# A change to a kernel

A Trainium2 kernel in raw Bass. Each change is traced through the code before it is run; then its result is given, and at the end why.

## The inputs

From the reference program:

~~~python
kernel_name = 'mk_decoder_postln_d1_seqx_r4_7d43ac'
~~~

The reference program's inputs, by name, type and shape:

~~~text
x: float32 [32, 256, 256]
ctx_1024: float32 [32, 256, 256]
mask_BxSxS2_bf0: bool [32, 256, 256]
L0_attn_lmlg: float32 [256]
L0_attn_theta: float32 [256]
L0_attn_last_conv_init: float32 [256]
L0_xattn_Wq: float32 [256, 256]
L0_xattn_bq: float32 [256]
L0_xattn_Wk: float32 [256, 256]
L0_xattn_bk: float32 [256]
L0_xattn_Wv: float32 [256, 256]
L0_xattn_bv: float32 [256]
L0_xattn_ln_g: float32 [256]
L0_xattn_ln_b: float32 [256]
L0_ffn_scale: float32 [256]
L0_ffn_centroids: float32 [8, 256]
L0_ffn_up_w: float32 [8, 256, 1024]
L0_ffn_down_w: float32 [8, 512, 256]
~~~

## The kernel

This version passes the check below. Parts that the changes do not touch are left out, as marked.

~~~python
import numpy as np
import concourse.bass as bass
from concourse import mybir
from contextlib import ExitStack
F32 = mybir.dt.float32
F32R = mybir.dt.float32r
BF16 = mybir.dt.bfloat16
U32 = mybir.dt.uint32
I32 = mybir.dt.int32
ALU = mybir.AluOpType
ACT = mybir.ActivationFunctionType
AX = mybir.AxisListType
P = 128
SEQ, TOK, C = 32, 256, 256
NCH = C // P
NTC = TOK // P
H = 16
DH = C // H
HPC = H // NCH
E, HID = 8, 512
HCH = HID // P
UPW, DNW = NCH * 2 * HID, HCH * C
LN_EPS, RMS_EPS = 1e-5, 1e-6
ROWW = C + 2
CAP = SEQ * TOK + P
PAD = E * CAP
NTILES = SEQ * TOK // P + E - 1
SETUP_DVE = 23
CENT_SQ = 20
PICK = 6
SLOT = 6
PARAMS = 11
BIAS = 18
UP_STEPS = 26
UP_PARTS = 4
HI_AT = {(SEQ - 3, 14): (0,), (SEQ - 2, 4): (1,), (SEQ - 2, 8): (4,), (SEQ - 1, 1): (2,), (SEQ - 1, 6): (3,)}
LO_AT = {(SEQ - 2, 3): (0,), (SEQ - 2, 10): (1,), (SEQ - 1, 3): (4,), (SEQ - 1, 8): (2,), (SEQ - 1, 13): (3,)}
PIECES = (0, 1, 4, 2, 3, 5, 6, 7)
EARLY = 12
LEAD = 13
UNROLL = 8
NOID = 1 << 20
STACK = 3 * DH
AUG = STACK + 1
TWO_PI_A = 6.28125
TWO_PI_B = float(np.float32(2 * np.pi - TWO_PI_A))
TWO_PI_C = float(np.float32(2 * np.pi - TWO_PI_A - TWO_PI_B))
ROUND = 1.5 * 2 ** 23
class Item:
    def __init__(self, i, k):
        self.i, self.k = i, k
        self.runtime = not isinstance(i, int)
    def __add__(self, d):
        return Item(self.i, self.k + d)
    def __sub__(self, d):
        return Item(self.i, self.k - d)
    def mod(self, m):
        return self.k % m
    def times(self, c, j=0):
        return self.i * (UNROLL * c) + (self.k * c + j) if self.runtime else self.k * c + j
    def uses(self, m):
        return self.i * (UNROLL // m) + (self.k // m + 1) if self.runtime else self.k // m + 1
    def edge(self):
        return not 5 <= self.k < SEQ - 3
    def within(self, lo, hi):
        return self.runtime or lo <= self.k < hi
def build(nc, x, ctx_in, lmlg, theta, last_conv, Wq, bq, Wk, bk, Wv, bv, ln_g, ln_b, ffn_scale, centroids, up_w, down_w, out):
    stack = ExitStack()
    with stack:
        def sb(name, shape, dt=F32):
            return stack.enter_context(nc.sbuf_tensor(name, shape, dt))
        def bank(name, scope=stack):
            return scope.enter_context(nc.psum_tensor(name, [P, 512], F32))
        def sem(name):
            return stack.enter_context(nc.semaphore(name))
        q_dram = nc.dram_tensor("q_pieces", (2, NCH, 2, P, TOK), F32)
        k_dram = nc.dram_tensor("k_pieces", (2, NCH, 2, P, TOK), F32)
        buckets = nc.dram_tensor("buckets", (PAD + P, ROWW), F32)
# ... lines 79 to 95 left out
        def sb1(name, shape, dt=F32):
            return phase1.enter_context(nc.sbuf_tensor(name, shape, dt))
# ... lines 98 to 104 left out
        k32 = sb1("k32", [P, NCH, TOK])
        q_hi = sb1("q_hi", [P, NCH, TOK], F32R)
        q_lo = sb1("q_lo", [P, NCH, TOK], F32R)
        k_hi = sb1("k_hi", [P, NCH, TOK], F32R)
        k_lo = sb1("k_lo", [P, NCH, TOK], F32R)
# ... lines 110 to 113 left out
        VW = DH + 1
        q_st0 = sb1("q_st0", [P, HPC, TOK], F32R)
        k_st0 = sb1("k_st0", [P, HPC, TOK], F32R)
        q_st1 = sb1("q_st1", [P, HPC, TOK], F32R)
        k_st1 = sb1("k_st1", [P, HPC, TOK], F32R)
        q_st, k_st = [q_st0, q_st1], [k_st0, k_st1]
        probs = sb1("probs", [P, 8, NTC, TOK])
        v_aug = sb1("v_aug", [P, 4, NTC, H * VW + 32 - VW])
# ... lines 122 to 143 left out
        before = sb1("before", [P, P], BF16)
# ... lines 145 to 148 left out
        neg_max = sb1("neg_max_sb", [P, 2, NTC, H])
        nm_row = sb1("nm_row", [HPC, TOK], F32R)
        lm_t, th_t, turns, angle, angle2 = (probs[:, k, 0, :] for k in range(5))
        trig = probs[:, 5]
# ... lines 153 to 179 left out
        def sb2(name, shape, dt=F32):
            return stack.enter_context(nc.sbuf_tensor(name, shape, dt))
# ... lines 182 to 185 left out
        names = """angles_in past_in params fill setup_pool setup_dve setup_act setup_pe pads ups ident_ok
            x_in0 x_in1 ctx_in0 ctx_in1 conv u_ok ln1 rstd1 x1_ok x1T_pe x1T_ok ctT_pe ctT_ok
            q_pe q_ok k_pe k_ok q_cut k_cut v_pe v_ok q_out0 q_out1 k_out0 k_out1 stack0 stack1 s_pe max_ok
            negT neg_ok neg_in0 neg_in1 t_pe exp_ok pv o_ev x_pe o_ok qn_pe qn_ok oq_ok lnx rstdx
            x1b_ok y_ok ln2 rstd2 x2_ok rms xw_ok offset nx_ok xnT_pe xnT_ok dist_pe pick rank_pe slot_ok
            id_ok scat0 scat1 pool_waits sp_waits dve_waits"""
        s = {n: sem(n) for n in names.split()}
        x_in, ctx_in_s, q_out, k_out, stack_in = ([s[a + "0"], s[a + "1"]] for a in ("x_in", "ctx_in", "q_out", "k_out", "stack"))
        neg_in, scat = [s["neg_in0"], s["neg_in1"]], [s["scat0"], s["scat1"]]
        def wait(eng, name, item, per=1, j=None):
            if not item.runtime and item.k >= SEQ:
                item, j = Item(0, SEQ - 1), per
            wait_value(eng, name, item.times(per, per if j is None else j))
        def wait_value(eng, name, v):
            sm = s[name] if isinstance(name, str) else name
            if isinstance(v, int):
                if v > 0:
                    eng.wait_ge(sm, v)
            else:
                eng.wait_ge(sm, v)
                after_register_wait(eng)
        def wait_ring(eng, sm, item, ring, per):
            if not item.runtime:
                while item.k >= SEQ:
                    item = item - ring
            wait_value(eng, sm, item.uses(ring) * per)
        def after_register_wait(eng):
            if eng.engine in (mybir.EngineType.Pool, mybir.EngineType.SP):
                eng.sem_inc(s["pool_waits" if eng.engine == mybir.EngineType.Pool else "sp_waits"], 1)
        def steps(eng, body, end=SEQ):
            for n in range(-2, end):
                body(Item(0, n))
        def active(item):
            return item.within(0, SEQ)
        x_v = x.rearrange("n (c p) d -> p (n c) d", p=P)
        c_v = ctx_in.rearrange("n (c p) d -> p (n c) d", p=P)
        def bcast(v):
            return v.rearrange("(a n) -> a n", a=1).to_broadcast([P, C])
        def experts():
            RING = 4
            MAIN = NTILES - EARLY
# ... lines 227 to 236 left out
            picked = sb2("picked", [1, MAIN, E])
            old = HPC * TOK + 8 * NTC * TOK + 4 * NTC * (H * VW + 32 - VW)
            sb2("beside_x1", [P, old - RING * ROWW - 2 * C - 4 * NCH * P - 2 * HID - 2 * HCH * P - 2 * C - 2 * DNW - 2 * MAIN * E])
            count = sb2("count", [1, E])
# ... lines 241 to 258 left out
            def const_wait(eng):
                if eng.engine in (mybir.EngineType.Pool, mybir.EngineType.SP):
                    eng.sem_inc(z["pool_waits" if eng.engine == mybir.EngineType.Pool else "sp_waits"], 1)
            def wait_value(eng, name, v):
                sm = z[name] if isinstance(name, str) else name
                if isinstance(v, int):
                    if v > 0:
                        eng.wait_ge(sm, v)
                else:
                    eng.wait_ge(sm, v)
                    const_wait(eng)
            def wait(eng, name, item, per=1, j=None):
                wait_value(eng, name, item.times(per, per if j is None else j))
            def wait_ring(eng, sm, item, ring, per):
                wait_value(eng, sm, item.uses(ring) * per)
            def steps(eng, body):
                loops = (NTILES - 2 - LEAD) // UNROLL
                for n in range(-2, LEAD):
                    body(Item(0, n))
                with eng.Fori(0, loops) as i:
                    for k in range(UNROLL):
                        body(Item(i, LEAD + k))
                for n in range(LEAD + UNROLL * loops, NTILES + 2):
                    body(Item(0, n))
            def is_step(t, k):
                return not t.runtime and t.k == k
            def active(item):
                return item.within(0, NTILES)
            def sync(sp):
                def tails(part):
                    sp.wait_ge(z["table"], 2)
                    for e in (2 * part, 2 * part + 1):
                        r = sp.value_load(tail_row[0:1, e:e + 1], min_val=0, max_val=PAD - P)
                        sp.dma_start(buckets[bass.ds(r, P), :], pad_row[:, :]).then_inc(z["tails"], 16)
                def load_down(d):
                    wait(sp, "y_pe", d - 2)
                    r = sp.value_load(tile_dn[0:1, bass.ds(d.times(1), 1)], min_val=0, max_val=(E - 1) * HCH)
                    sp.dma_start(dn_sb[:, d.mod(2)].rearrange("p (o n) -> p o n", o=HCH), dn_v[:, bass.ds(r, HCH), :]).then_inc(dn_in[d.mod(2)], 16)
                def step(t):
# ... lines 298 to 315 left out
                    for part in range(E // 2):
                        if is_step(n, 8 + part):
                            tails(part)
                sp.wait_ge(s["t_pe"], H * SEQ)
                sp.wait_ge(z["early"], EARLY_TABLE)
                for p in range(2):
# ... lines 322 to 364 left out
                def up(ps, xT, off):
                    terms = [(w, src, c) for c in range(NCH) for w, src in ((0, up_hi), (0, up_sb), (1, up_hi))]
                    for k, (w, src, c) in enumerate(terms):
                        last = t_.matmul(ps[:, :], xT[:, w, c * P:(c + 1) * P], src[:, bass.ds(off + c * 2 * HID, HID)],
                                         start=(k == 0), stop=(k == len(terms) - 1))
                    return last
# ... lines 371 to 411 left out
                def setup(ins):
                    done[0] += 1
                    ins.then_inc(z["early"], 1)
                    dve.wait_ge(z["early"], done[0])
# ... lines 416 to 442 left out
                def setup(ins):
                    done[0] += 1
                    ins.then_inc(z["table"], 1)
                    dve.wait_ge(z["table"], done[0])
# ... lines 447 to 513 left out
        with nc.Block() as block:
            @block.sync
            def _(sp):
                def load_x(item):
                    if not active(item):
                        return
                    p = item.mod(2)
                    wait(sp, "u_ok", item - 2)
                    sp.dma_start(xt[:, p], x_v[:, bass.ds(item.times(NTC), NTC), :]).then_inc(x_in[p], 16)
                def load_context(item):
                    if not active(item):
                        return
                    p = item.mod(2)
                    wait(sp, "ctT_pe", item - 2)
                    sp.dma_start(ct[:, p], c_v[:, bass.ds(item.times(NTC), NTC), :]).then_inc(ctx_in_s[p], 16)
                def send_neg(item, half):
                    if not active(item):
                        return
                    p = item.mod(2)
                    wait(sp, "neg_ok", item, 2, half + 1)
                    sp.dma_start(q_st[half][64 * p + STACK:64 * p + AUG, :, :].bitcast(F32),
                                 nm_row[:, :].bitcast(F32)).then_inc(neg_in[half], 16)
                def write_piece(item, dram, w, piece, out):
                    if active(item):
                        sp.dma_start(dram[item.mod(2), :, w].rearrange("o p t -> p o t"), piece[:, :, :].bitcast(F32))\
                            .then_inc(out[item.mod(2)], 16)
                def read_stack(item, half, st, dram, out, once, twice):
                    if not active(item):
                        return
                    p = item.mod(2)
                    b = 64 * p
                    wait_ring(sp, out[p], item, 2, 32)
                    wait(sp, "t_pe", item - 2, H, HPC * (half + 1))
                    pieces = dram[p, half].rearrange("w (c h) t -> (w c) h t", h=HPC)
                    sp.dma_start(st[half][b + once:b + once + DH, :, :].bitcast(F32), pieces[0:DH]).then_inc(stack_in[half], 16)
                    sp.dma_start(st[half][b + twice:b + twice + 2 * DH, :, :].bitcast(F32), pieces).then_inc(stack_in[half], 16)
                def read_q(item, half):
                    read_stack(item, half, q_st, q_dram, q_out, 0, DH)
                def read_k(item, half):
                    if item.k == 0:
                        sp.wait_ge(s["fill"], 3)
                    read_stack(item, half, k_st, k_dram, k_out, 2 * DH, 0)
                for dst, src in ((lm_t, lmlg), (th_t, theta)):
                    sp.dma_start(dst, bcast(src)).then_inc(s["angles_in"], 16)
                for c in range(NTC):
                    sp.dma_start(state[:, 0, c, :], bcast(last_conv)).then_inc(s["past_in"], 16)
                load_x(Item(0, 0))
                load_context(Item(0, 0))
                load_context(Item(0, 1))
                for dst, src in ((wq_sb, Wq), (wk_sb, Wk), (wv_sb, Wv)):
                    sp.dma_start(dst[:, :, :], src.rearrange("(o p) c -> p o c", p=P)).then_inc(s["params"], 16)
                for dst, src in ((bq_sb, bq), (bk_sb, bk), (scale_col, ffn_scale)):
                    sp.dma_start(dst[:, :], src.rearrange("(o p) -> p o", p=P), allow_slow_non_contiguous=True).then_inc(s["params"], 16)
                for dst, src in ((g_bc[:, :], ln_g), (b_bc[:, :], ln_b), (scale_bc[:, :], ffn_scale)):
                    sp.dma_start(dst, bcast(src)).then_inc(s["params"], 16)
                sp.dma_start(bv_bc, bcast(bv)).then_inc(s["params"], 16)
                sp.dma_start(cent, centroids).then_inc(s["params"], 16)
                def write_keys(item):
                    if active(item):
                        wait(sp, "k_ok", item, 4, 2)
                    write_piece(item, k_dram, 0, k_hi, k_out)
                    if active(item):
                        wait(sp, "k_cut", item)
                    write_piece(item, k_dram, 1, k_lo, k_out)
                def ups(k):
                    for part in range(k * E * UP_PARTS // UP_STEPS, (k + 1) * E * UP_PARTS // UP_STEPS):
                        e, n = part // UP_PARTS, UPW // UP_PARTS
                        row, col = divmod(part % UP_PARTS * n, 2 * HID)
                        at = part * n
                        sp.dma_start(up_sb[:, at:at + n].bitcast(F32), up_w[e, row * P:(row + 1) * P, col:col + n]).then_inc(s["ups"], 16)
                def step(t):
                    nxt, kv = t + 1, t + 2
                    load_x(t + 3)
                    load_context(t + 4)
                    send_neg(t - 1, 1)
                    if t.k == -2:
                        write_keys(kv)
                    if active(nxt):
                        for half in range(2):
                            wait(sp, stack_in[half], nxt - 2, 64)
                        wait(sp, "q_ok", nxt, 4, 2)
                    write_piece(nxt, q_dram, 0, q_hi, q_out)
                    read_k(nxt, 0)
                    if active(nxt):
                        wait(sp, "q_cut", nxt)
                    write_piece(nxt, q_dram, 1, q_lo, q_out)
                    read_q(nxt, 0)
                    if t.k > -2:
                        write_keys(kv)
                    send_neg(t, 0)
                    if 0 <= t.k < UP_STEPS:
                        ups(t.k)
                    read_q(nxt, 1)
                    read_k(nxt, 1)
                steps(sp, step, SEQ + 1)
                sync2(sp)
            @block.gpsimd
            def _(pool):
                g = nc.gpsimd
                g.memset(ones_bf[:, :], 1.0).then_inc(s["setup_pool"], 1)
                g.memset(ident[:, :], 0.0).then_inc(s["ident_ok"], 1)
                pool.wait_ge(s["ident_ok"], 1)
# ... lines 616 to 644 left out
                def conv_products(item):
                    if not active(item):
                        return
                    wait(pool, "conv", item - 1, 5)
                    if item.k == 1:
                        wait(pool, "x1_ok", item - 1, 2)
                    g.tensor_tensor(by_re[:, :, :, :], state[:, 0].unsqueeze(1).to_broadcast(both), pair_b, ALU.mult).then_inc(s["conv"], 1)
                def conv_real(item):
                    if not active(item):
                        return
                    wait(pool, "conv", item, 5, 1)
                    wait(pool, "u_ok", item - 1)
                    g.tensor_tensor(state[:, 0], by_re[:, 1], state[:, 1], ALU.subtract).then_inc(s["conv"], 1)
                def conv_imag(item, j):
                    if not active(item):
                        return
                    if j == 0:
                        wait(pool, "conv", item, 5, 2)
                        g.tensor_tensor(state[:, 1], state[:, 1], re_b, ALU.mult).then_inc(s["conv"], 1)
                    else:
                        wait(pool, "conv", item, 5, 3)
                        g.tensor_tensor(state[:, 1], state[:, 1], by_re[:, 0], ALU.add).then_inc(s["conv"], 1)
                def conv_input(item):
                    if not active(item):
                        return
                    wait_ring(pool, x_in[item.mod(2)], item, 2, 16)
                    wait(pool, "conv", item, 5, 4)
                    g.tensor_tensor(state[:, 0], state[:, 0], xt[:, item.mod(2)], ALU.add).then_inc(s["conv"], 1)
                def rstd(item, ready, per, mv, rs, done):
                    if not active(item):
                        return
                    wait(pool, ready, item, per)
                    g.tensor_scalar(rs[:, 0], mv[:, :, 1], LN_EPS, None, ALU.add).then_inc(s[done], 1)
                    wait(pool, done, item, 2, 1)
                    g.tensor_tensor(rs[:, 1], rs[:, 0], neg_half[:, :].to_broadcast([P, NTC]), ALU.pow).then_inc(s[done], 1)
# ... lines 680 to 692 left out
                def weigh(item):
                    if not active(item):
                        return
                    wait(pool, "x2_ok", item, 2)
                    wait(pool, "nx_ok", item - 1, 2)
                    g.tensor_tensor(xw[:, :, :], row[:, item.mod(2), :, 0:C], scale_bc[:, :].unsqueeze(1).to_broadcast([P, NTC, C]),
                                    ALU.mult).then_inc(s["xw_ok"], 1)
                def scatter(item):
                    if not active(item):
                        return
                    p = item.mod(2)
                    wait(pool, "slot_ok", item, SLOT)
                    wait(pool, "id_ok", item)
                    wait(pool, "rms", item, 4)
                    for c in range(NTC):
                        g.indirect_dma_start(out=buckets[:, :], out_offset=bass.IndirectOffsetOnAxis(ap=slot[:, p, c:c + 1], axis=0),
                                             in_=row[:, p, c, :], in_offset=None, bounds_check=PAD - 1,
                                             oob_is_err=False).then_inc(scat[p], 16)
                def offset(item):
                    if not active(item):
                        return
                    wait(pool, "nx_ok", item, 2)
                    wait(pool, "pick", item - 1, PICK, 2)
                    g.tensor_tensor(dist[:, 0], cent_norm[:, :].unsqueeze(1).to_broadcast([P, NTC, E]),
                                    nx[:, :].unsqueeze(2).to_broadcast([P, NTC, E]), ALU.add).then_inc(s["offset"], 1)
                def cut(item, src, hi, lo, ready, done, out):
                    if not active(item):
                        return
                    wait(pool, ready, item, 4)
                    wait_ring(pool, out[(item - 1).mod(2)], item - 1, 2, 32)
                    g.tensor_tensor(lo[:, :, :], src, hi[:, :, :].bitcast(F32), ALU.subtract).then_inc(s[done], 1)
                def add_bias(a):
                    if not active(a):
                        return
                    wait(pool, "x1_ok", a, 2)
                    wait(pool, "x1T_pe", a)
                    g.tensor_tensor(x1[:, a.mod(4)], x1[:, a.mod(4)], b_bc[:, :].unsqueeze(1).to_broadcast([P, NTC, C]),
                                    ALU.add).then_inc(s["x1b_ok"], 1)
                def root_x(a):
                    rstd(a, "lnx", 4, mvx, rsx, "rstdx")
                def root_2(a):
                    rstd(a, "ln2", 4, mv2, rs2, "rstd2")
                def step(t):
                    n, a, b = t + 1, t - 2, t - 3
                    first = t.k < 0
                    if first:
# ... lines 739 to 742 left out
                    if n.k > 0:
                        cut(n, q32[:, :, :], q_hi, q_lo, "q_ok", "q_cut", q_out)
                    offset(b)
                    conv_real(t + 3)
# ... lines 747 to 784 left out
            def _(act):
# ... lines 786 to 795 left out
                a_.activation(trig[:, 1], angle2, ACT.Sin).then_inc(s["setup_act"], 1)
                for half in range(2):
                    a_.activation(k_st[half][:, :, :].rearrange("p h t -> p (h t)"),
                                  ones_bf[:, 0:1].to_broadcast([P, HPC * TOK]), ACT.Copy).then_inc(s["fill"], 1)
                def neg_round(item, half, b):
                    wait(act, "negT", item, 2, half + 1)
                    wait_value(act, neg_in[1 - half], item.times(16, 16 * half))
                    a_.activation(nm_row[:, :], M_ps[b][0:HPC, 0:TOK], ACT.Copy).then_inc(s["neg_ok"], 1)
                def upper(e):
                    if e == 0:
                        act.wait_ge(s["ups"], 16 * E * UP_PARTS)
                        act.wait_ge(s["u_ok"], SEQ)
                        act.wait_ge(s["conv"], 5 * SEQ)
                    if e == 1:
                        act.wait_ge(s["ctT_pe"], SEQ)
                    if e == 2:
                        act.wait_ge(s["q_pe"], 2 * SEQ)
                        act.wait_ge(s["v_pe"], 2 * SEQ)
                        act.wait_ge(s["qn_pe"], SEQ)
                        act.wait_ge(s["q_cut"], SEQ)
                        act.wait_ge(s["k_cut"], SEQ)
                    if e == 3:
                        for p in range(2):
                            act.wait_ge(q_out[p], 32 * SEQ // 2)
                            act.wait_ge(k_out[p], 32 * SEQ // 2)
                    if e == 4:
                        act.wait_ge(s["x1_ok"], 2 * SEQ)
                    if e == 5:
                        act.wait_ge(s["t_pe"], H * SEQ - HPC)
                    if e == 7:
                        act.wait_ge(s["t_pe"], H * SEQ)
                    at = slice(e * UPW, (e + 1) * UPW)
                    a_.activation(up_hi[:, at], up_sb[:, at].bitcast(F32), ACT.Copy).then_inc(z["up_hi"], 1)
                def copy_sums(item, pair):
                    wait(act, "pv", item, 4, 2 * pair + 2)
                    if pair == 0:
                        wait(act, "x_pe", item - 1, 2)
                    a_.activation(oT[:, 2 * pair:2 * pair + 2, :].rearrange("p g t -> p (g t)"), O_ps[:, :], ACT.Copy).then_inc(s["o_ev"], 1)
                def copy_context(item):
                    if not active(item):
                        return
                    wait(act, "ctT_pe", item)
                    wait(act, "v_pe", item - 1, 2)
                    a_.activation(ctT[:, :, :].rearrange("p o t -> p (o t)"), M_ps[0][:, :], ACT.Copy).then_inc(s["ctT_ok"], 1)
                def copy_values(item):
                    if not active(item):
                        return
                    wait(act, "v_pe", item, 2)
                    wait(act, "pv", item - 4, 4)
                    a_.activation(v_aug[:, item.mod(4), :, 0:H * VW].rearrange("p k (h w) -> p k h w", w=VW)[:, :, :, 0:DH],
                                  M_ps[1][:, :].rearrange("p (k h w) -> p k h w", k=NTC, w=DH), ACT.Relu).then_inc(s["v_ok"], 1)
                def exponentials(prv, h):
                    if not active(prv):
                        return
                    wait(act, "t_pe", prv, H, h + 1)
                    if h % 4 == 0:
                        used = prv.times(4, h // 4 - 1) if h >= 8 else (prv - 1).times(4, h // 4 + 3)
                        wait_value(act, "pv", used)
                    a_.activation(probs[:, h % 8].rearrange("p k t -> p (k t)"), T_ps[h % 2][:, :], ACT.Exp,
                                  scale=DH ** -0.5).then_inc(s["exp_ok"], 1)
                def copy_rows(b, at):
                    if not active(b):
                        return
                    wait(act, "xnT_pe", b)
                    wait(act, "dist_pe", b - 1)
                    a_.activation(xnT[:, :, :].rearrange("p o t -> p (o t)"), M_ps[at][:, :], ACT.Copy).then_inc(s["xnT_ok"], 1)
                def squares(b):
                    if not active(b):
                        return
                    wait(act, "xw_ok", b)
                    wait(act, "rms", b, 4)
                    wait(act, "offset", b - 1)
                    for c in range(NTC):
                        if c:
                            wait(act, "nx_ok", b, 2, 1)
                        a_.activation(junk[:, :], xw[:, c], ACT.Square, scale=row[:, b.mod(2), c, C:C + 1],
                                      accum_out=nx[:, c:c + 1]).then_inc(s["nx_ok"], 1)
# ... lines 873 to 893 left out
                def between(t):
                    i, j, k = last3
                    if is_step(t, 0):
                        copy_rows(j, 2)
                        squares(j)
                    if is_step(t, 2):
                        squares(k)
                        copy_rows(k, 0)
                def step(t):
                    prv, n, kv, a, b = t - 1, t + 1, t + 2, t - 2, t - 3
                    for h in range(H):
# ... lines 905 to 919 left out
                            copy_context(kv + 1)
                        if h == 4 and t.k == -1:
                            copy_values(kv - 1)
                            copy_context(kv)
                        if h == 1 and active(prv):
                            neg_round(prv, 1, 2)
                        if h == 9 and active(t):
                            neg_round(t, 0, 0)
                        if h == 2 and active(a):
                            copy_sums(a, 1)
                        if h == 3:
                            if active(n):
                                wait(act, "q_pe", n, 2)
                                wait(act, "qn_pe", n - 1)
                                wait_ring(act, q_out[(n - 1).mod(2)], n - 1, 2, 32)
                                for dst in (q_hi, q32):
                                    for c in range(NCH):
                                        a_.activation(dst[:, c], M_ps[0][:, c * TOK:(c + 1) * TOK], ACT.Relu,
                                                      bias=bq_sb[:, c:c + 1]).then_inc(s["q_ok"], 1)
                        if h == 7 and active(kv):
                            wait(act, "k_pe", kv, 2)
                            wait(act, "k_cut", kv - 1)
                            wait_ring(act, k_out[(kv - 1).mod(2)], kv - 1, 2, 32)
                            for dst in (k_hi, k32):
                                for c in range(NCH):
                                    a_.activation(dst[:, c], M_ps[1][:, c * TOK:(c + 1) * TOK], ACT.Relu,
                                                  bias=bk_sb[:, c:c + 1]).then_inc(s["k_ok"], 1)
                        if h == 3:
                            copy_rows(b, 2)
                        if h == 13 and t.k != -2:
                            copy_values(kv)
# ... lines 951 to 960 left out
            def _(pe):
                t_ = nc.tensor
                pe.wait_ge(s["ident_ok"], 2)
                def centroid_flip():
                    wait(pe, "qn_ok", Item(0, 0))
                    for c in range(NCH):
                        last = t_.transpose(M_ps[2][:, c * E:(c + 1) * E], cent[:, c * P:(c + 1) * P], ident[0:E, 0:E])
                    last.then_inc(s["setup_pe"], 1)
                def centroid_norms():
                    pe.wait_ge(s["setup_dve"], CENT_SQ)
                    for c in range(NCH):
                        last = t_.matmul(M_ps[2][:, 64:64 + E], ones_r[:, :].bitcast(F32), cent_sq[:, c, :], start=(c == 0), stop=(c == NCH - 1))
                    last.then_inc(s["setup_pe"], 1)
                def flip(dst, src):
                    for oc in range(NCH):
                        for tc in range(NTC):
                            last = t_.transpose(dst[:, oc * TOK + tc * P:oc * TOK + (tc + 1) * P], src[:, tc, oc * P:(oc + 1) * P], ident[:, :])
                    return last
                def neg_flip(item, half, b):
                    wait(pe, "max_ok", item, H, HPC * (half + 1))
                    for c in range(NTC):
                        last = t_.transpose(M_ps[b][0:HPC, c * P:(c + 1) * P], neg_max[:, item.mod(2), c, half * HPC:(half + 1) * HPC], ident[:, :])
                    last.then_inc(s["negT"], 1)
                def weighted_sum(item, grp):
                    wait(pe, "exp_ok", item, H, 4 * grp + 4)
                    if grp == 0:
                        wait(pe, "v_ok", item)
                    wait_value(pe, "o_ev", item.times(2, grp // 2))
                    for kc in range(NTC):
                        for j in range(4):
                            h = 4 * grp + j
                            last = t_.matmul(O_ps[32 * j:32 * j + 32, (grp % 2) * TOK:(grp % 2 + 1) * TOK],
                                             v_aug[:, item.mod(4), kc, h * VW:h * VW + 32], probs[:, h % 8, kc, :],
                                             start=(kc == 0), stop=(kc == NTC - 1))
                    last.then_inc(s["pv"], 1)
                def project(dst, w, xT, oc):
                    for ic in range(NCH):
                        last = t_.matmul(dst[:, oc * TOK:(oc + 1) * TOK], w[:, ic, oc * P:(oc + 1) * P], xT[:, ic, :],
                                         start=(ic == 0), stop=(ic == NCH - 1))
                    return last
# ... lines 1001 to 1012 left out
                                         start=False, stop=(c == NTC - 1 and ic == NCH - 1))
                    last.then_inc(s["v_pe"], 1)
                def flip_context(item):
                    if not active(item):
                        return
                    wait_ring(pe, ctx_in_s[item.mod(2)], item, 2, 16)
                    wait(pe, "neg_ok", item - 3, 2, 1)
                    if (item - 3).edge():
                        wait(pe, "q_ok", item - 2, 4)
                        wait(pe, "o_ok", item - 5, 4)
                    flip(M_ps[0], ct[:, item.mod(2)]).then_inc(s["ctT_pe"], 1)
                def scores(cur, h):
                    if not active(cur):
                        return
                    if h % HPC == 0:
                        wait(pe, stack_in[h // HPC], cur, 64)
                    wait_value(pe, "max_ok", cur.times(H, h - 1))
                    base = 64 * cur.mod(2)
                    for c in range(NTC):
                        last = t_.matmul(S_ps[h % 2][:, c * TOK:(c + 1) * TOK], q_st[h // HPC][base:base + STACK, h % HPC, c * P:(c + 1) * P],
                                         k_st[h // HPC][base:base + STACK, h % HPC, :], start=True, stop=True)
                    last.then_inc(s["s_pe"], 1)
                def transposed_scores(prv, h):
                    if not active(prv):
                        return
                    if h % HPC == 0:
                        wait(pe, neg_in[h // HPC], prv, 16)
                    wait_value(pe, "exp_ok", prv.times(H, h - 1))
                    base = 64 * prv.mod(2)
                    for c in range(NTC):
                        last = t_.matmul(T_ps[h % 2][:, c * TOK:(c + 1) * TOK], k_st[h // HPC][base:base + AUG, h % HPC, c * P:(c + 1) * P],
                                         q_st[h // HPC][base:base + AUG, h % HPC, :], start=True, stop=True)
                    last.then_inc(s["t_pe"], 1)
                def flip_sums(a, c):
                    for g4 in range(H // 4):
                        last = t_.transpose(M_ps[1 - c][:, g4 * P:(g4 + 1) * P], oT[:, g4, c * P:(c + 1) * P], ident[:, :])
                    last.then_inc(s["x_pe"], 1)
                def distances(b):
                    wait(pe, "xnT_ok", b)
                    for c in range(NTC):
                        for oc in range(NCH):
                            last = t_.matmul(M_ps[2][:, c * E:(c + 1) * E], xnT[:, oc, c * P:(c + 1) * P], centT[:, oc, :],
                                             start=(oc == 0), stop=(oc == NCH - 1))
                    last.then_inc(s["dist_pe"], 1)
                def ranks(b):
                    wait(pe, "pick", b, PICK)
                    r0, r1, tot = 64, 64 + E, 64 + 2 * E
                    t_.matmul(M_ps[2][:, r0:r0 + E], before[:, :], onehot_bf[:, 0, :], start=True, stop=True)
                    t_.matmul(M_ps[2][:, r1:r1 + E], before[:, :], onehot_bf[:, 1, :], start=True, stop=False)
                    t_.matmul(M_ps[2][:, r1:r1 + E], ones_bf[:, :], onehot_bf[:, 0, :], start=False, stop=True)
                    t_.matmul(M_ps[2][:, tot:tot + E], ones_bf[:, :], onehot_bf[:, 0, :], start=True, stop=False)
                    t_.matmul(M_ps[2][:, tot:tot + E], ones_bf[:, :], onehot_bf[:, 1, :], start=False, stop=True)\
                        .then_inc(s["rank_pe"], 1)
                def flip_rows(b, at):
                    wait(pe, "x2_ok", b, 2)
                    flip(M_ps[at], row[:, b.mod(2)]).then_inc(s["xnT_pe"], 1)
                def keep_busy(n, ps):
                    for _ in range(n):
                        t_.matmul(ps[:, 0:P], ident[:, :], ident[:, :], start=True, stop=True)
                def drain():
                    i, j, k = last3
                    def pair(h):
                        transposed_scores(k, h)
                        transposed_scores(k, h + 1)
# ... lines 1077 to 1129 left out
                def step(t):
                    cur, prv, n, kv, a, b = t, t - 1, t + 1, t + 2, t - 2, t - 3
                    for h in range(H):
                        if t.k == -1 and h == 4:
# ... lines 1134 to 1144 left out
                        if h % 2 == 0:
                            for head in (h, h + 1):
                                scores(cur, head)
                                transposed_scores(prv, head)
                        if h == 0 and t.k == -2:
# ... lines 1150 to 1160 left out
                        if h == 2 and kv.k == 0:
                            pe.wait_ge(s["params"], PARAMS * 16)
                            pe.wait_ge(s["setup_pool"], 12)
                        if h == 3 and cur.k == 0:
                            centroid_flip()
                        if h == 9 and cur.k == 0:
                            centroid_norms()
                        if h in (2, 3) and active(n):
# ... lines 1169 to 1194 left out
                        if h == 4 and t.k == -1:
                            for half in range(NTC):
                                values(kv - 1, half)
                            wait(pe, "q_ok", n, 4)
                            flip_context(kv)
# ... lines 1200 to 1209 left out
                        if h == 9:
                            if active(cur):
                                wait(pe, "o_ok", a, 4)
                                if t.edge():
                                    wait(pe, "q_ok", n, 4)
                                    wait(pe, "ctT_ok", kv)
                                neg_flip(cur, 0, 0)
                        if h in (11, 12) and t.k != -2:
                            values(kv, h - 11)
# ... lines 1219 to 1239 left out
            def _(dve):
                v = nc.vector
                done = [0]
                def setup(ins):
                    done[0] += 1
                    ins.then_inc(s["setup_dve"], 1)
                    dve.wait_ge(s["setup_dve"], done[0])
# ... lines 1247 to 1275 left out
                def bias_pieces():
                    dve.wait_ge(s["params"], PARAMS * 16)
                    for k in range(3):
                        at = slice(32 * k, 32 * k + 1)
                        setup(v.tensor_copy(bv_cut[at, :].rearrange("p (c d) -> p c d", c=NTC), bv_bc[at, :].unsqueeze(1).to_broadcast([1, NTC, C])))
                        if k < 2:
                            setup(v.tensor_copy(bv_bf, bv_bc))
                            setup(v.tensor_tensor(bv_bc, bv_bc, bv_bf, ALU.subtract))
                    assert done[0] == BIAS
                def centroids_scaled():
                    dve.wait_ge(s["setup_pe"], 1)
                    ctv = centT[:, :, :].rearrange("p o e -> p (o e)")
                    setup(v.tensor_scalar(ctv, M_ps[2][:, 0:NCH * E], -2.0, None, ALU.mult))
                    setup(v.scalar_tensor_tensor(cent_sq[:, :, :].rearrange("p o e -> p (o e)"), ctv, 0.25, ctv, ALU.mult, ALU.mult))
                    assert done[0] == CENT_SQ
                    for o_ in range(NCH):
                        setup(v.tensor_scalar(centT[:, o_], centT[:, o_], scale_col[:, o_:o_ + 1], None, ALU.mult))
                def centroids_squared():
                    dve.wait_ge(s["setup_pe"], 2)
                    setup(v.tensor_copy(cent_norm[:, :], M_ps[2][:, 64:64 + E]))
                    assert done[0] == SETUP_DVE
                def first_cuts():
                    wait(dve, "q_ok", Item(0, 0), 4)
                    v.tensor_tensor(q_lo[:, :, :], q32[:, :, :], q_hi[:, :, :].bitcast(F32), ALU.subtract).then_inc(s["q_cut"], 1)
                def first_key_cut():
                    wait(dve, "k_ok", Item(0, 0), 4)
                    v.tensor_tensor(k_lo[:, :, :], k32[:, :, :], k_hi[:, :, :].bitcast(F32), ALU.subtract).then_inc(s["k_cut"], 1)
                def stats(item, src, st, name):
                    for c in range(NTC):
                        v.bn_stats(st[:, c], src[:, c]).then_inc(s[name], 1)
                def moments(item, st, mv, name):
                    wait(dve, name, item, 4, 2)
                    dve.sem_inc(s["dve_waits"], 1)
                    for c in range(NTC):
                        v.bn_aggr(mv[:, c], st[:, c]).then_inc(s[name], 1)
                def maxima(cur, h):
                    if not active(cur):
                        return
                    wait(dve, "s_pe", cur, H, h + 1)
                    if h == 0:
                        wait(dve, "negT", cur - 2, 2)
                    v.tensor_reduce(neg_max[:, cur.mod(2), :, h], S_ps[h % 2][:, :].rearrange("p (c t) -> p c t", c=NTC),
                                    AX.X, ALU.max, negate=True).then_inc(s["max_ok"], 1)
                def step(t):
                    cur, prv, nn, a, b = t, t - 1, t + 2, t - 2, t - 3
                    if t.k == -2:
                        first_state()
                    for h in range(H):
                        if h % 2 == 0:
                            maxima(cur, h)
                            maxima(cur, h + 1)
                        if h == 0 and active(nn):
                            wait(dve, "x1_ok", nn - 1, 2)
# ... lines 1329 to 1408 left out
                def lower(e):
                    dve.wait_ge(z["up_hi"], PIECES.index(e) + 1)
                    at = slice(e * UPW, (e + 1) * UPW)
                    v.tensor_tensor(up_sb[:, at], up_sb[:, at].bitcast(F32), up_hi[:, at].bitcast(F32), ALU.subtract).then_inc(z["lo_dve"], 1)
                def write_rows(b):
                    wait(dve, "rstd2", b, 2)
                    wait_ring(dve, scat[b.mod(2)], b - 2, 2, 16 * NTC)
                    for c in range(NTC):
                        v.tensor_scalar(row[:, b.mod(2), c, 0:C], y2[:, c], mv2[:, c, 0:1], rs2[:, 1, c:c + 1],
                                        ALU.subtract, ALU.mult).then_inc(s["x2_ok"], 1)
                    v.tensor_copy(row[:, b.mod(2), :, C + 1].bitcast(I32), ids[:, b.k]).then_inc(s["id_ok"], 1)
                def add_first(a):
                    wait(dve, "rstdx", a, 2)
                    wait(dve, "x1b_ok", a)
                    for c in range(NTC):
                        wait(dve, "y_ok", a, 4, c + 1)
                        v.scalar_tensor_tensor(y2[:, c], y1[:, c], rsx[:, 1, c:c + 1], x1[:, a.mod(4), c],
                                               ALU.mult, ALU.add).then_inc(s["y_ok"], 1)
                def attended(a):
                    for c in range(NTC):
                        for stage in range(2):
                            divide(a, c, stage)
                    for c in range(NTC):
                        add_queries(a, c)
                    wait(dve, "oq_ok", a, 2)
                    stats(a, oq, stx, "lnx")
                    moments(a, stx, mvx, "lnx")
                def normed(a):
                    add_first(a)
                    wait(dve, "y_ok", a, 4)
                    stats(a, y2, st2, "ln2")
                    moments(a, st2, mv2, "ln2")
# ... lines 1441 to 1483 left out
                def divide(a, c, stage):
                    src = M_ps[1 - c][:, :].rearrange("p (h w) -> p h w", w=32)
                    if stage == 0:
                        wait(dve, "x_pe", a, 2, c + 1)
                        v.reciprocal(rden[:, c], src[:, :, DH]).then_inc(s["o_ok"], 1)
                    else:
                        wait(dve, "o_ok", a, 4, 2 * c + 1)
                        v.tensor_tensor(o[:, c].rearrange("p (h w) -> p h w", w=DH), src[:, :, 0:DH],
                                        rden[:, c].unsqueeze(2).to_broadcast([P, H, DH]), ALU.mult).then_inc(s["o_ok"], 1)
                def add_queries(a, c):
                    if c == 0:
                        wait(dve, "qn_ok", a)
                    wait(dve, "o_ok", a, 4, 2 * c + 2)
                    v.tensor_tensor(oq[:, c].rearrange("p (o h w) -> p o h w", o=NCH, h=HPC),
                                    o[:, c].rearrange("p (o h w) -> p o h w", o=NCH, h=HPC),
                                    qn[:, a.mod(4), c].rearrange("p (o w h) -> p o h w", o=NCH, h=HPC),
                                    ALU.add).then_inc(s["oq_ok"], 1)
                def gain(a, c):
                    wait(dve, "lnx", a, 4, 3 + c)
                    v.scalar_tensor_tensor(y1[:, c], oq[:, c], mvx[:, c, 0:1], g_bc[:, :],
                                           ALU.subtract, ALU.mult).then_inc(s["y_ok"], 1)
# ... lines 1505 to 1550 left out
TABLE = 21
EARLY_TABLE = 18
_INS = ["x", "ctx_1024", "L0_attn_lmlg", "L0_attn_theta", "L0_attn_last_conv_init", "L0_xattn_Wq", "L0_xattn_bq",
        "L0_xattn_Wk", "L0_xattn_bk", "L0_xattn_Wv", "L0_xattn_bv", "L0_xattn_ln_g", "L0_xattn_ln_b",
        "L0_ffn_scale", "L0_ffn_centroids", "L0_ffn_up_w", "L0_ffn_down_w"]
_BY_CHANNEL = {"L0_xattn_Wq", "L0_xattn_bq", "L0_xattn_Wk", "L0_xattn_bk"}
def kernel(**inputs):
# ... lines 1558 to 1561 left out
    for name in _INS:
# ... lines 1563 to 1568 left out
        args.append(nc.dram_tensor(f"in_{name}", a.shape, mybir.dt.from_np(a.dtype), kind="ExternalInput").ap())
    args.append(nc.dram_tensor("out_0", (SEQ, TOK, C), F32, kind="ExternalOutput").ap())
# ... lines 1571 to 1574 left out
~~~

## The check

Each version is built for the chip and then run in the instruction-level simulator with its race detector on. The run must end, and the outputs must be finite and agree with the reference within bounds. A version can fail by a data race, a semaphore race, a deadlock, NaN or inf, wrong values, a read of memory that it has not written, or a refusal by the build. The simulator fills memory that was never written with NaN and refuses most reads of bytes that still belong to an earlier tile. The race detector takes semaphore waits and drains, with what follows from them, as order. Queue order serves between TensorE's matmuls and transposes, except in the row-tile case below; on another engine it does not order a compute instruction's write after an earlier compute instruction's read, whatever the distance. It also counts as data races, when nothing orders them, two engines on one PSUM bank and 32-partition quadrant, reads included; two matmuls from different row tiles of one tiling mode into one bank and quadrant; and two Pool instructions in which different Q7 cores both read or both write the same 16 partitions, the cores being counted from each operand's start partition. A wait on an engine's compute instruction covers its earlier compute instructions. Most reads of SBUF or PSUM bytes last written under another tensor's name are refused, padding included.

## Change 1, to the kernel above

~~~diff
--- before.py
+++ after.py
@@ -42,6 +42,7 @@
 NOID = 1 << 20
 STACK = 3 * DH
 AUG = STACK + 1
+STACKED = (16 * 5, 16 * 4)
 TWO_PI_A = 6.28125
 TWO_PI_B = float(np.float32(2 * np.pi - TWO_PI_A))
 TWO_PI_C = float(np.float32(2 * np.pi - TWO_PI_A - TWO_PI_B))
@@ -547,6 +548,16 @@
                     pieces = dram[p, half].rearrange("w (c h) t -> (w c) h t", h=HPC)
                     sp.dma_start(st[half][b + once:b + once + DH, :, :].bitcast(F32), pieces[0:DH]).then_inc(stack_in[half], 16)
                     sp.dma_start(st[half][b + twice:b + twice + 2 * DH, :, :].bitcast(F32), pieces).then_inc(stack_in[half], 16)
+                def write_q(item, w, piece):
+                    if active(item):
+                        sp.dma_start(q_dram[item.mod(2), 1, w], piece[:, 1, :].bitcast(F32)).then_inc(q_out[item.mod(2)], 16)
+                def send_q(item):
+                    if not active(item):
+                        return
+                    b = 64 * item.mod(2)
+                    wait(sp, "t_pe", item - 2, H, HPC)
+                    for at, piece in ((0, q_hi), (DH, q_hi), (2 * DH, q_lo)):
+                        sp.dma_start(q_st[0][b + at:b + at + DH, :, :].bitcast(F32), piece[:, 0, :].bitcast(F32)).then_inc(stack_in[0], 16)
                 def read_q(item, half):
                     read_stack(item, half, q_st, q_dram, q_out, 0, DH)
                 def read_k(item, half):
@@ -570,6 +581,8 @@
                 sp.dma_start(cent, centroids).then_inc(s["params"], 16)
                 def write_keys(item):
                     if active(item):
+                        for half in range(2):
+                            wait(sp, stack_in[half], item - 2, STACKED[half])
                         wait(sp, "k_ok", item, 4, 2)
                     write_piece(item, k_dram, 0, k_hi, k_out)
                     if active(item):
@@ -590,14 +603,14 @@
                         write_keys(kv)
                     if active(nxt):
                         for half in range(2):
-                            wait(sp, stack_in[half], nxt - 2, 64)
+                            wait(sp, stack_in[half], nxt - 2, STACKED[half])
                         wait(sp, "q_ok", nxt, 4, 2)
-                    write_piece(nxt, q_dram, 0, q_hi, q_out)
+                    write_q(nxt, 0, q_hi)
                     read_k(nxt, 0)
                     if active(nxt):
                         wait(sp, "q_cut", nxt)
-                    write_piece(nxt, q_dram, 1, q_lo, q_out)
-                    read_q(nxt, 0)
+                    write_q(nxt, 1, q_lo)
+                    send_q(nxt)
                     if t.k > -2:
                         write_keys(kv)
                     send_neg(t, 0)
@@ -720,6 +733,8 @@
                         return
                     wait(pool, ready, item, 4)
                     wait_ring(pool, out[(item - 1).mod(2)], item - 1, 2, 32)
+                    if lo is q_lo:
+                        wait(pool, stack_in[0], item - 1, STACKED[0])
                     g.tensor_tensor(lo[:, :, :], src, hi[:, :, :].bitcast(F32), ALU.subtract).then_inc(s[done], 1)
                 def add_bias(a):
                     if not active(a):
@@ -815,6 +830,7 @@
                         act.wait_ge(s["q_cut"], SEQ)
                         act.wait_ge(s["k_cut"], SEQ)
                     if e == 3:
+                        act.wait_ge(stack_in[0], STACKED[0] * SEQ)
                         for p in range(2):
                             act.wait_ge(q_out[p], 32 * SEQ // 2)
                             act.wait_ge(k_out[p], 32 * SEQ // 2)
@@ -932,6 +948,7 @@
                                 wait(act, "q_pe", n, 2)
                                 wait(act, "qn_pe", n - 1)
                                 wait_ring(act, q_out[(n - 1).mod(2)], n - 1, 2, 32)
+                                wait(act, stack_in[0], n - 1, STACKED[0])
                                 for dst in (q_hi, q32):
                                     for c in range(NCH):
                                         a_.activation(dst[:, c], M_ps[0][:, c * TOK:(c + 1) * TOK], ACT.Relu,
@@ -1025,7 +1042,7 @@
                     if not active(cur):
                         return
                     if h % HPC == 0:
-                        wait(pe, stack_in[h // HPC], cur, 64)
+                        wait(pe, stack_in[h // HPC], cur, STACKED[h // HPC])
                     wait_value(pe, "max_ok", cur.times(H, h - 1))
                     base = 64 * cur.mod(2)
                     for c in range(NTC):
~~~

### Trace

1. Hunks in order.
- `STACKED = (80, 64)`: per-item counts of `stack0` and `stack1`.
- `write_q`: DMA of chunk 1 of `q_hi`/`q_lo` to `q_dram[p, 1, w]`, +16 on `q_out[p]`. `send_q`: three SBUF-to-SBUF DMAs from chunk 0 into `q_st[0]`, +16 each on `stack_in[0]`.
- `write_keys`: new waits on both stack semaphores for `item - 2`.
- Sync `step`: 64 becomes `STACKED[half]`; `write_q` and `send_q` replace `write_piece` and `read_q(nxt, 0)`.
- Pool `cut`: wait on `stack_in[0]` for `item - 1` before writing `q_lo`.
- `upper(3)`: wait for `stack_in[0]` at 80·32.
- ScalarE `h == 3`: wait on `stack_in[0]` for `n - 1`.
- PE `scores`: waits `STACKED[h // HPC]`.

2. Do the counts add up? `stack0` per item: `read_k` two DMAs and `send_q` three, 5·16 = 80. `stack1`: `read_q(nxt, 1)` and `read_k(nxt, 1)`, 4·16 = 64. `q_out[p]` still gets two DMAs per item, 32, which is what `wait_ring(..., 2, 32)` and `32 * SEQ // 2` expect. `wait` gives 80·(k+1): 80 for item 0, 2560 for item 31, equal to `STACKED[0] * SEQ`. All constants agree.

3. Is the layout of `send_q` the old one? Old: `"w (c h) t -> (w c) h t"` with h = 8 takes source partition c·8+h to destination partition c, slot h. `read_q` put hi at `b+0:b+16` and hi, lo at `b+16:b+48`. New: source `[128, 256]`, destination `[16, 8, 256]`, 32768 elements each, runs of 256 floats. In element order source partition p lands at (p // 8, p % 8), and the list `(0, q_hi), (DH, q_hi), (2 * DH, q_lo)` gives the same row order. Both sides take partitions from dim 0 only, and both are F32, so no cast is asked of the SP queue. The sides differ in shape; the Trainium skill, "DMA: Bandwidth & Descriptors", says the engine count is chosen to divide both slowest dims (128 and 16, so 16), which allows unequal dims. `send_neg` has the same form, `[1, 8, 256]` from `[8, 256]`. The values are those of the old path, and the operands are legal.

4. Are the sources written before `send_q` reads them? SP passes `wait(sp, "q_ok", nxt, 4, 2)`, both `q_hi` chunks (item 0: 2; item 31: 126), then `wait(sp, "q_cut", nxt)` for `q_lo`. For item 0 `first_cuts` writes `q_lo` and raises `q_cut`. The bytes are written under the names read.

5. Is the destination free? Rows `b:b+48` of `q_st[0]` were read by `transposed_scores` of item k−2, heads 0 to 7. `wait(sp, "t_pe", item - 2, H, HPC)` asks 16(k−2)+8, the value `read_stack` used for half 0: nothing for items 0 and 1, 8 for item 2, 472 for item 31. A wait on a TensorE instruction covers the earlier `scores` of that item. `send_neg` writes row `b+48`, disjoint from the three blocks.

6. Are `q_hi` and `q_lo` overwritten under the new DMAs? ScalarE writes `q_hi` of item n after `stack_in[0] >= 80·n`, Pool writes `q_lo` after the same value; for n = 1 that is 80, all five DMAs of item 0. `upper(3)` adds 2560 before reusing the space. These close the hazard provided the value can only be reached by the item meant.

7. Can increments of item n fill 80·n while a DMA of item n−1 is in flight? The same page warns of exactly this for DMAs that share a semaphore. Item n first raises `stack0` in `read_k(nxt, 0)`, which SP issues after `wait(sp, "q_ok", nxt, 4, 2)`. That value comes from ScalarE's `q_hi` activations, which follow ScalarE's own wait for 80·n. So every item-n increment follows a wait that saw 80·n from items up to n−1 alone, and ScalarE's wait is unambiguous.
Pool waits for 80·n after `q_ok` = 4n+4, when `read_k(n, 0)` may be adding 32 more. The value 80·n was already reached in ScalarE's wait, ahead of `q_ok`; the same increments meet it on every schedule. `send_q(n)` itself follows `q_cut`.
PE waits 80(cur+1); item cur+1 increments follow ScalarE's wait for that same 80(cur+1), so they cannot fill it.

8. What waits left with `read_q(nxt, 0)`? `wait_ring(sp, q_out[p], item, 2, 32)` and the `t_pe` wait. The second is in `send_q`. The first remains in `read_q(nxt, 1)`, the only reader of `q_dram` now, and it reads `q_dram[p, 1]`, both pieces written by `write_q`; half 0 is neither written nor read. Reuse of `q_dram[p, 1]` by item n is guarded by `stack1 >= 64(n−1)` in the step. Did the removed wait order `write_keys(kv)`? It covered only `q_out`. `k_dram[kv.mod(2)]` was last read by `read_k(kv − 2)`; the new waits ask 80(kv−1) and 64(kv−1), at t = 5 (kv = 7) 480 and 384, items 0 to 5.

9. Are those two new waits unambiguous? At step t they ask for items up to t, while item t+1's five `stack0` DMAs are in flight; by step 7 these follow ScalarE's wait for 80(t+1). For `stack1`, item t+1's DMAs are issued later in the step, after `write_keys`, so the semaphore cannot exceed 64(t+1) and the wait sees exactly those. For kv = 0 and 1 the values are not positive and are skipped. `stack1` increments of item t+1 now always follow an SP wait for 64(t+1) up to t = 29; for item 31 `read_q(31, 1)` waits `t_pe` of item 29, and `q_out` for 31, whose `q_lo` depends on lines partly left out; that path kept its waits apart from the constant.

10. Deadlock? ScalarE at step t, h = 3, needs `send_q(t)`, issued in SP's step t−1 after `q_cut(t)` and `t_pe` 16(t−2)+8, both from earlier steps. Before `send_q` SP executes the same waits as it did before `read_q(nxt, 0)`, and ScalarE already waited for `q_out` of item n−1, whose `q_lo` write is issued directly ahead of `send_q`. `write_keys` waits for DMAs that SP issued in step t−1. `upper(3)` needs `send_q(31)` of SP step 30, needing `t_pe` 472; it already waited for `q_out` of item 31. The step t = −1 ordering on PE, DVE and Pool is partly left out. No cycle appears in the printed lines.

11. Weighing. Counts, layout and sources hold; no certain fault was found. The riskiest new access is the rewrite of `q_hi` while `send_q` of the previous item reads it, closed by `wait(act, stack_in[0], n - 1, STACKED[0])`, which also keeps consecutive items apart on `stack0`. Residual risk lies in the builder's handling of the 128-to-16-partition DMA, then in Pool's late wait being reported. The forecast is a pass.

Verdict before the run: it passes the check (chance of passing: 80 in 100).

### Result

The version passed the check. It also gave the right result on a Trainium2 chip.

## Why change 1 passed

A near version failed with a data race:

~~~text
RaceCondition: Single-core race (core 0)
WRITE(k_pieces) without proper synchronization with prior op READ(k_pieces) that updates stack1 to 48, but this WRITE only waited on stack1 >= 0. Both are SDMA packets (numbered per (queue, engine) ring, over the whole run, in the order their producers registered them): prior is packets on HWDGE queue of SP (qSPDynamicHW) engines 0,1,2,3,4,5,6,7,8,9,10,11,12,13,14,15 (#35 on engine 0); current is packets on HWDGE queue of SP (qSPDynamicHW) engines 0,1,2,3,4,5,6,7,8,9,10,11,12,13,14,15 (#46 on engine 0): the two DMAs spray these bytes over their engines differently (or the simulator does not kn [cut]
[cut]
~~~

From that version to this one:

~~~diff
--- before.py
+++ after.py
@@ -582,4 +582,6 @@
                 def write_keys(item):
                     if active(item):
+                        for half in range(2):
+                            wait(sp, stack_in[half], item - 2, STACKED[half])
                         wait(sp, "k_ok", item, 4, 2)
                     write_piece(item, k_dram, 0, k_hi, k_out)
~~~

The weak place was not the new SBUF-to-SBUF DMAs but the reuse of `k_dram[p]`. `write_keys(kv)` overwrites the slot that `read_k(kv − 2)` read in SP's previous step. The message names `WRITE(k_pieces)` against a read that "updates stack1 to 48". In step t = −1 `read_q(0, 1)` brings `stack1` to 16 and 32, and the first DMA of `read_k(0, 1)` to 48. The write is likely `write_keys` of item 2 at t = 0. There the step's own wait asks for `nxt − 2` = −1 and is skipped, which fits "only waited on stack1 >= 0".

The rule: sharing SP's queue does not order a DMA's write after an earlier DMA's read when the two spread the bytes over the engines differently; the sure order is a wait on the earlier DMA's completion semaphore. The Trainium skill, "DMA: Bandwidth & Descriptors", says nothing orders DMAs across the 16 engines, and the message agrees.

The same lines stand in the original kernel. There `read_q(nxt, 0)` waited for `q_out`, the completion of a DMA issued after those reads, just before `write_keys`; that likely ordered them (not run in isolation). The change removed that wait from this position. `wait(sp, stack_in[half], item - 2, STACKED[half])` restores the order directly: 80 and 64 for item 2, all of item 0's reads. The chip run was right too; the near version on a chip is not run.

The trace in hindsight. Step 8 decided it: it named the reuse of `k_dram[kv.mod(2)]` and the new waits, 480 and 384 at kv = 7, which recount correctly. One answer is false: step 8 dismissed the removed wait with "It covered only `q_out`", while the near version's race shows that the order of `write_keys` was lost with the change and that the new waits, added as a pair, are necessary; the message names `stack1` alone, so the need for the `stack0` wait is not shown. Step 11 ranked the `q_hi` rewrite as riskiest and omitted this pair. Steps 9 and 10 rested partly on left-out lines. The result settles both residual doubts: the 128-to-16-partition DMA built and gave right values on the chip, and Pool's late wait on `stack0` was not reported.

To carry over. When a change removes or moves a DMA-completion wait on an issuing engine, check every later DMA write from that engine into a reused DRAM slot, including slots of other tensors, for a wait on the semaphore of the DMAs that last read the slot.
